# A change to a kernel

A Trainium2 kernel in raw Bass. Each change is traced through the code before it is run; then its result is given, and at the end why.

## The inputs

From the reference program:

~~~python
kernel_name = 'mk_metaformer_d4_conv_nhwc128_r4_2532b5'
~~~

The reference program's inputs, by name, type and shape:

~~~text
x: float32 [1, 128, 128, 32]
L0_conv_ln_in_w: float32 [32]
L0_conv_ln_in_b: float32 [32]
L0_conv_Wga: float32 [32, 32]
L0_conv_bga: float32 [32]
L0_conv_Wla: float32 [32, 32]
L0_conv_bla: float32 [32]
L0_conv_Wgb: float32 [32, 32]
L0_conv_bgb: float32 [32]
L0_conv_Wlb: float32 [32, 32]
L0_conv_blb: float32 [32]
L0_conv_ln_o_w: float32 [32]
L0_conv_ln_o_b: float32 [32]
L0_conv_Wgo: float32 [32, 32]
L0_conv_bgo: float32 [32]
L0_conv_Wlo: float32 [32, 32]
L0_conv_blo: float32 [32]
L0_ffn_gate_w: float32 [16, 32]
L0_ffn_gate_b: float32 [16]
L0_ffn_weight1: float32 [16, 33, 128]
L0_ffn_weight2: float32 [16, 129, 32]
L1_conv_mask: float32 [1, 128, 128]
L1_conv_w_ap: float32 [32, 32]
L1_conv_b_ap: float32 [32]
L1_conv_w_ag: float32 [32, 32]
L1_conv_b_ag: float32 [32]
L1_conv_w_bp: float32 [32, 32]
L1_conv_b_bp: float32 [32]
L1_conv_w_bg: float32 [32, 32]
L1_conv_b_bg: float32 [32]
L1_conv_w_g: float32 [32, 32]
L1_conv_b_g: float32 [32]
L1_conv_w_z: float32 [32, 32]
L1_conv_b_z: float32 [32]
L1_conv_ln_in_w: float32 [32]
L1_conv_ln_in_b: float32 [32]
L1_conv_ln_out_w: float32 [32]
L1_conv_ln_out_b: float32 [32]
L1_ffn_W: float32 [32, 32]
L1_ffn_V: float32 [32, 32]
L1_ffn_gamma: float32 [32]
L1_ffn_beta: float32 [32]
L2_conv_W: float32 [9, 32, 32]
L2_ffn_W: float32 [32, 32]
L2_ffn_V: float32 [32, 32]
L2_ffn_gamma: float32 [32]
L2_ffn_beta: float32 [32]
L3_conv_norm_g: float32 [32]
L3_conv_norm_b: float32 [32]
L3_conv_w1: float32 [32, 64]
L3_conv_b1: float32 [64]
L3_conv_w2: float32 [32, 64]
L3_conv_b2: float32 [64]
L3_conv_wg: float32 [32, 32]
L3_conv_bg: float32 [32]
L3_conv_onorm_g: float32 [32]
L3_conv_onorm_b: float32 [32]
L3_conv_wo: float32 [32, 32]
L3_conv_bo: float32 [32]
L3_ffn_router_w: float32 [32, 8]
L3_ffn_router_b: float32 [8]
L3_ffn_expert_w: float32 [8, 32, 32]
L3_ffn_expert_b: float32 [8, 32]
~~~

## The kernel

This version passes the check below. Parts that the changes do not touch are left out, as marked.

~~~python
from contextlib import ExitStack
import concourse.bass as bass
from concourse import mybir
from concourse.alu_op_type import AluOpType as ALU
F32 = mybir.dt.float32
I32 = mybir.dt.int32
BF16 = mybir.dt.bfloat16
ACT = mybir.ActivationFunctionType
AX = mybir.AxisListType
N = 128
C = 32
G, S = 4, 32
NC = N * C
GC = G * C
BANK = 512
Q = 8
LAG = 2
LOADS = 4
SQ = S // Q
E0, K0, H0 = 16, 8, 128
SEG = N // E0
SEGI = N // SEG
# ... lines 23 to 25 left out
HALF_ROWS = G * C // 2
# ... lines 27 to 36 left out
STREAM_ORDER = ((0, 1), (1, 0))
ROWCH = N // CHUNK
ROWS_S = ROWCH // STREAMS
GENERAL_ROUNDS = G * NCH - 1
GENERAL_SCANS = ROWCH - 1
# ... lines 42 to 54 stand in the diff
    [(f"{l}_w", 160) for l in ("L0", "L1", "L3")] + [(f"{l}_wo", 32) for l in ("L0", "L1", "L3")]
    + [(f"{l}_{v}", 1) for l in ("L0", "L1", "L3") for v in ("lnw", "lnb", "low", "lob")]
    + [("gate", E0), ("gate_b", 1), ("conv", TAPS * C)]
    + [(f"{l}_{v}", n) for l in ("R1", "R2") for v, n in (("W", C), ("VT", C), ("gamma", 1), ("beta", 1))]
    + [("router", E3), ("expert", E3 * C)]
# ... lines 60 to 70 left out
class Stage:
    def __init__(self, name, src, dst, scratch, eps, e2):
        self.name, self.s, self.at = name, {}, {}
        self.src, self.dst, self.scratch = src, dst, scratch
        self.eps, self.e2 = eps, e2
        self.ready = None
# ... lines 77 to 82 stand in the diff
        def sb(name, shape, dt=F32):
            return ctx.enter_context(nc.sbuf_tensor(name, shape, dt))
        def sem(name):
            return ctx.enter_context(nc.semaphore(name))
        XR = sb("x_rows", [N, NC])
        XC = sb("x_cols", [N, NC])
        Z = sb("z", [N, NC])
# ... lines 90 to 93 left out
        GATE = sb("gate", [N, NC])
        SIG = sb("sig", [N, SLOTS, 2 * GC])
        TMP = sb("tmp", [N, 2, 2 * BANK])
# ... lines 97 to 99 left out
        stats = sb("stats", [N, 4, N])
        moments = sb("moments", [N, Q, SQ * G, 3])
        ident = sb("ident", [N, N])
        d32 = sb("d32", [N, C])
        d16 = sb("d16", [N, E0])
        e16 = sb("e16", [E0, SEG, E0])
# ... lines 106 to 111 stand in the diff
        shift = sb("shift", [N, N])
        eps = sb("eps", [N, 4])
        onesf = sb("onesf", [1, N])
        warm_out = sb("warm_out", [1, 32])
        wp = {l: sb(f"wp_{l}", [GC, 2, 5 * C]) for l in TRIS}
# ... lines 117 to 121 left out
        last = sb("last", [C, G, C])
        gate_cent = sb("gate_cent", [GC, E0])
# ... lines 124 to 126 left out
        def bank(b, cols=BANK, n=1):
            return PSUM[:, b * BANK:b * BANK + (n - 1) * BANK + cols]
        def blocks(t):
            return t[:, 0:NC].rearrange("p (g s c) -> p g s c", g=G, s=S)
        def pcol(name, rows=GC):
            a, n = PAR[name]
            return par[0:rows, a:a + n]
# ... lines 134 to 141 left out
        const_pool = sem("const_pool")
        const_dve = sem("const_dve")
        const_act = sem("const_act")
        X_LOADED = [[(x_in[q * LOADS // Q], 16 * G)] for q in range(Q)]
# ... lines 146 to 156 stand in the diff
        }
        shared = {}
        def stage(name, kinds, own="", src=None, dst=None, scratch=None, eps=0, e2=0.0):
            L = Stage(name, src, dst, scratch, eps, e2)
            for kind in kinds.split():
                if kind not in shared:
                    shared[kind] = [0, {}]
                    for word in families[kind].split():
                        shared[kind][1][word.split(":")[0]] = sem(f"{kind}_{word.split(':')[0]}")
                before, sems = shared[kind]
                shared[kind][0] += 1
                for word in families[kind].split():
                    key, n = word.split(":")
                    L.s[key], L.at[key] = sems[key], before * int(n)
            for key in own.split():
                L.s[key], L.at[key] = sem(f"{name}_{key}"), 0
            return L
        def wait_all(eng, levels):
# ... lines 175 to 191 stand in the diff
        t0.ready = X_LOADED
        f0.ready = x_chunks(t0)
        t1.ready = [[(f0.s["done"], min(2 * (q % 4) + 2 + SEGI * (q // 4), SEGI // 2))] for q in range(Q)]
        r1.ready = x_chunks(t1)
        v1.ready = x_done(r1)
        sc.ready = [turned(v1)] * Q
        v2.ready = x_done(sc)
        r2.ready = [turned(v2)] * Q
        t3.ready = x_chunks(r2)
        f3.ready = x_chunks(t3)
        for L in (t0, t1, t3, f3):
# ... lines 203 to 208 stand in the diff
        def ln_parts():
            return [stats[:, k, :].rearrange("p (q s g) -> p q s g", q=Q, g=G) for k in (0, 3)]
        def ln_moment(q, k):
            return moments[:, q, :, k].rearrange("p (s g) -> p s g", g=G)
        def over_c(t):
            return t.unsqueeze(3).to_broadcast([N, SQ, G, C])
        def by_block(t):
            return t[:, 0:NC].rearrange("p (s g c) -> p s g c", g=G, s=S)
        LN_STEPS = Q + LAG
        def last_channel(L):
            return C - 1 if "one" in L.s else C
        def ln_dve_step(dve, L, u):
            X4 = by_block(L.src) if L is sc else blocks(L.src).rearrange("p g s c -> p s g c")
            Z4 = by_block(Z)
            STD, RSTD = ln_parts()
            q, before = u, u - 1
            if 0 <= q < Q:
                wait_all(dve, L.ready[q])
                for s in range(SQ):
                    for g in range(0, G, 2):
                        k = s * G + g
                        m = dve.bn_stats(moments[:, q, k:k + 2, :].rearrange("p k m -> p (k m)"),
                                         X4[:, SQ * q + s, g:g + 2, :].rearrange("p g c -> p c g"))
                m.then_inc(L.s["moments"], 1)
            if 0 <= before < Q:
# ... lines 234 to 245 stand in the diff
            if 0 <= q < Q:
                act.wait_ge(L.s["moments"], L.at["moments"] + q + 1)
                act.activation(STD[:, q], ln_moment(q, 2), ACT.Sqrt, bias=eps[:, L.eps:L.eps + 1],
                               scale=(1.0 + L.e2) / C).then_inc(L.s["std"], 1)
                if q == Q - 1 and L.function is not None:
                    warm_table(act, L.function)
            q = u - LAG
            if 0 <= q < Q:
# ... lines 254 to 257 left out
                if L is r1 or L is r2:
                    dst = ZTIME[:, :, 4 * q:4 * q + 4].rearrange("p n s -> p s n")
                act.activation(dst, bank(q % 2).rearrange("p (s n) -> p s n", s=4), ACT.Copy).then_inc(L.s["zt"], 1)
        def ln_pool_step(pool, L, u):
# ... lines 262 to 274 stand in the diff
                                   RSTD[:, q].unsqueeze(3).to_broadcast([N, SQ, G, c]), ALU.mult).then_inc(L.s["z"], 1)
        def ln_dve(dve, L):
            for u in range(LN_STEPS):
                ln_dve_step(dve, L, u)
# ... lines 279 to 293 left out
        def turn_pe(pe, L, b, src, ps="zt_ps", act="zt_act", dve="zt_dve"):
            if b >= 2:
                pe.wait_ge(L.s[dve if b % 2 else act], L.at[dve if b % 2 else act] + b // 2)
            for k in range(4):
                m = pe.transpose(bank(b % 2)[:, k * N:(k + 1) * N], src(4 * b + k), ident[:, :])
            m.then_inc(L.s[ps], 1)
        def turn_copy(eng, L, b, dst, done, ps="zt_ps"):
            eng.wait_ge(L.s[ps], L.at[ps] + b + 1)
            if b % 2:
                eng.tensor_copy(dst, bank(b % 2)).then_inc(L.s[done], 1)
            else:
                eng.activation(dst, bank(b % 2), ACT.Copy).then_inc(L.s[done], 1)
        AS_FREED = [6, 7, 2, 3, 4, 5]
        def wait_output_read(pe, L, b):
            T = L.outputs_of
            if T is not None and b % 2 == 0 and b < 6:
                pe.wait_ge(T.s["o_mul"], T.at["o_mul"] + S // 4 - 2 + b // 2)
# ... lines 311 to 317 stand in the diff
                pe.wait_ge(L.s["zt"], L.at["zt"] + b - 1)
            for k in range(4):
                m = pe.transpose(bank(b % 2)[:, k * N:(k + 1) * N], block_of(Z)(4 * b + k), ident[:, :])
            m.then_inc(L.s["zt_ps"], 1)
# ... lines 322 to 324 left out
        def consts_pool(pool):
# ... lines 326 to 333 left out
            for k, v in enumerate((EPS_C * EPS, EPS, EPS_C)):
                pool.memset(eps[:, k:k + 1], v).then_inc(const_pool, 1)
            pool.memset(onesf[:, :], 1.0).then_inc(const_pool, 1)
            pool.memset(last[:, :, 0:C - 1], 0.0).then_inc(const_pool, 1)
            pool.memset(last[:, :, C - 1:], 1.0).then_inc(const_pool, 1)
            pool.memset(gw[:, :, :], 0.0).then_inc(const_pool, 1)
        def consts_dve(dve):
            dve.wait_ge(const_pool, POOL_CONSTS)
            i3 = ident[:, :]
            dve.tensor_reduce(d32[:, :], i3.rearrange("p (g c) -> p c g", g=G), AX.X, ALU.add).then_inc(const_dve, 1)
            dve.tensor_reduce(m4[:, :], i3.rearrange("p (g c) -> p g c", g=G), AX.X, ALU.add).then_inc(const_dve, 1)
            dve.tensor_reduce(d16[:, :], i3.rearrange("p (s e) -> p e s", e=E0), AX.X, ALU.add).then_inc(const_dve, 1)
            dve.tensor_reduce(m8[:, :], i3.rearrange("p (s e) -> p s e", e=E0), AX.X, ALU.add).then_inc(const_dve, 1)
            dve.wait_ge(const_dve, 4)
            g_c = [N, G, C]
            dve.tensor_scalar(cent[:, :].rearrange("p (g c) -> p g c", g=G), m4[:, :].unsqueeze(2).to_broadcast(g_c),
                              -1.0 / C, None, ALU.mult).then_inc(const_dve, 1)
            dve.wait_ge(const_dve, 5)
            dve.tensor_tensor(cent[:, :], cent[:, :], ident[:, :], ALU.add).then_inc(const_dve, 1)
            dve.tensor_scalar(same32[:, :, :], d32[:, :].unsqueeze(1).to_broadcast(g_c), 1.0 / G, None, ALU.mult)\
                .then_inc(const_dve, 1)
            dve.tensor_copy(same16[:, :, :], d16[:, :].unsqueeze(1).to_broadcast([N, SEG, E0])).then_inc(const_dve, 1)
            dve.tensor_copy(e16[:, :, :], d16[0:E0, :].unsqueeze(1).to_broadcast([E0, SEG, E0])).then_inc(const_dve, 1)
            dve.tensor_scalar(fold[:, :].rearrange("p (g c) -> p g c", g=G), m4[:, :].unsqueeze(2).to_broadcast(g_c),
                              d32[:, C - 1:C], -1.0, ALU.mult, ALU.mult).then_inc(const_dve, 1)
# ... lines 359 to 364 stand in the diff
                pe.matmul(out, lnb_at, w0, start=False, stop=False)
            return pe.matmul(out, last[0:1, :, :], b, start=False, stop=True)
        def by_groups(w, k):
            shape = [GC, k, G, C]
            return w.rearrange("p (k c) -> p k c", k=k).unsqueeze(2).to_broadcast(shape), \
                m4[:, :].unsqueeze(1).unsqueeze(3).to_broadcast(shape)
        TRI_W = 4
        def tri_weights1_dve(dve, L):
# ... lines 373 to 375 left out
            dve.tensor_scalar(lnb_at[l][:, :], last[:, :, :].rearrange("p g c -> p (g c)"), pcol(f"{l}_lnb", C), None,
                              ALU.mult).then_inc(sm, 1)
            dve.wait_ge(sm, L.at["w_half"] + 2)
            dve.tensor_tensor(wotmp[l][:, 0:GC].rearrange("p (g c) -> p g c", g=G),
                              wotmp[l][:, GC:].unsqueeze(1).to_broadcast([GC, G, C]),
                              m4[:, :].unsqueeze(2).to_broadcast([GC, G, C]), ALU.mult).then_inc(sm, 1)
        def tri_weights2_dve(dve, L):
            l, sm = L.name, L.s["w_dve"]
            dve.wait_ge(L.s["w_pe"], L.at["w_pe"] + 1)
            dve.wait_ge(const_dve, DVE_CONSTS)
            dve.tensor_tensor(wp[l][:, :, :], bank(L.wbank)[:, 0:5 * C].unsqueeze(1).to_broadcast([GC, 2, 5 * C]),
                              m2[:, :].unsqueeze(2).to_broadcast([GC, 2, 5 * C]), ALU.mult).then_inc(sm, 1)
# ... lines 388 to 390 left out
            if L is t0:
                dve.tensor_copy(gate_cent[:, :], bank(L.wbank)[:, 320:320 + E0]).then_inc(f0.s["w_gate"], 1)
        def tri_weights_pe(pe, L):
            l = L.name
            pe.wait_ge(const_dve, DVE_CONSTS)
# ... lines 396 to 402 left out
            fold_biases(pe, bank(L.wbank)[:, 0:5 * C], scaled[l][:, :], prow(f"{l}_b"), lnb_at[l][:, :], pcol(f"{l}_w", C))\
                .then_inc(L.s["w_pe"], 1)
        TRI_LN = 5
        KB = [2, 3, 4, 5]
# ... lines 407 to 412 left out
        def tri_pe(pe, L):
            l = L.name
            def project(s):
# ... lines 416 to 418 left out
                for h in range(2):
                    rows = slice(h * HALF_ROWS, (h + 1) * HALF_ROWS)
# ... lines 421 to 450 left out
            def out_project(b):
# ... lines 452 to 454 left out
                for k in range(4):
                    for h in range(2):
                        rows = slice(h * HALF_ROWS, (h + 1) * HALF_ROWS)
# ... lines 458 to 474 left out
        def k_copy(eng, L, b):
            eng.wait_ge(L.s["k_ps"], L.at["k_ps"] + b + 1)
            out = Z[:, :].rearrange("p (s g c) -> p c g s", g=G, c=C)[:, 4 * b:4 * b + 4]
            src = bank(KB[b % 4]).rearrange("p (c g s) -> p c g s", c=4, g=G)
# ... lines 479 to 482 left out
        def tri_act(act, L, after):
# ... lines 484 to 497 left out
            def out_square(b):
                act.wait_ge(L.s["o_ps"], L.at["o_ps"] + b + 1)
                act.activation(SQR[:, b * BANK:(b + 1) * BANK].rearrange("p (s h f) -> p h s f", s=4, h=2),
                               o_bank(b)[:, :, :, 1, :], ACT.Square).then_inc(L.s["o_sq"], 1)
            def out_deviation(b):
                act.wait_ge(L.s["o_sum"], L.at["o_sum"] + b + 1)
                act.activation(stats[:, 0, 16 * b:16 * b + 16], stats[:, 2, 16 * b:16 * b + 16], ACT.Sqrt,
                               bias=eps[:, 1:2], scale=1.0 / C).then_inc(L.s["o_std"], 1)
# ... lines 506 to 517 left out
        def gate_bias(eng, L, b):
            cols = slice(b * BANK, (b + 1) * BANK)
            eng.wait_ge(L.s["gate"], L.at["gate"] + 4 * b + 4)
            eng.tensor_tensor(L.scratch[:, cols].rearrange("p (n c) -> p n c", c=C),
                              GATE[:, cols].rearrange("p (n c) -> p n c", c=C),
                              bo[L.name][:, :].unsqueeze(1).to_broadcast([N, 16, C]), ALU.mult)\
                .then_inc(L.s["xg"], 1)
        def add_x(eng, L, b):
            x = L.scratch[:, b * BANK:(b + 1) * BANK].rearrange("p (s g c) -> p s g c", s=4, g=G)
            eng.wait_ge(L.s["xg"], L.at["xg"] + b + 1)
            eng.tensor_tensor(x, x, blocks(L.src)[:, :, 4 * b:4 * b + 4, :].rearrange("p g s c -> p s g c"), ALU.add)\
                .then_inc(L.s["xb"], 1)
        def masked_product(dve, s):
            for g in range(G):
                w = slice(g * 2 * C, (g + 1) * 2 * C)
                m = dve.scalar_tensor_tensor(out=to_ab(s)[:, g, :], in0=slot(s)[:, g // 2, g % 2, 2 * C:4 * C],
# ... lines 534 to 539 stand in the diff
                sig = SIG[:, s % SLOTS, :].rearrange("p (h g w) -> p h g w", h=2, g=2)
                if L is t1:
                    masked_product(dve, s)
                else:
                    dve.tensor_tensor(to_ab(s).rearrange("p (h g) w -> p h g w", h=2), slot(s)[:, :, :, 2 * C:4 * C], sig,
                                      ALU.mult).then_inc(L.s["lin"], 1)
            if L is t0:
                for b in range(1, C // 4, 2):
                    turn_copy(dve, L, b, BT[:, 4 * b:4 * b + 4, :], "bt_dve", "bt_ps")
                    if b == 5:
                        tri_weights1_dve(dve, t1)
                tri_weights1_dve(dve, t3)
            for b in range(1, C // 4, 2):
                k_copy(dve, L, b)
                if L is t0 and b == 1:
                    rec_weights1_dve(dve, r1)
                if L is t0 and b == 3:
                    rec_weights1_dve(dve, r2)
            if L is t0:
                f0_weights_dve(dve)
            def out_sum(b):
                dve.wait_ge(L.s["o_sq"], L.at["o_sq"] + b + 1)
                dve.tensor_reduce(stats[:, 2, 16 * b:16 * b + 16],
                                  SQR[:, b * BANK:(b + 1) * BANK].rearrange("p (n c) -> p n c", c=C), AX.X, ALU.add)\
                    .then_inc(L.s["o_sum"], 1)
# ... lines 565 to 572 stand in the diff
                                  o_bank(b)[:, :, :, 0, :],
                                  GATE[:, b * BANK:(b + 1) * BANK].rearrange("p (s h f) -> p h s f", s=4, h=2), ALU.mult)\
                    .then_inc(L.s["o_mul"], 1)
            for t in range(TRI_LN + LN_STEPS if after else S // 4 + 4):
                if 4 <= t < S // 4 + 4:
# ... lines 578 to 583 stand in the diff
                    ln_dve_step(dve, after, t - TRI_LN)
        def tri_pool(pool, L, after):
            X4 = blocks(L.src)
            XB = L.scratch
            pool.wait_ge(L.s["w_dve"], L.at["w_dve"] + TRI_W)
            for b in range(S // 4):
                gate_bias(pool, L, b)
                add_x(pool, L, b)
# ... lines 592 to 602 stand in the diff
                    pool.tensor_tensor(X4[:, :, 4 * b:4 * b + 4, :].rearrange("p g s c -> p s g c"),
                                       XB[:, b * BANK:(b + 1) * BANK].rearrange("p (s g c) -> p s g c", s=4, g=G),
                                       TMP[:, b % 2, 0:BANK].rearrange("p (s g c) -> p s g c", s=4, g=G), ALU.add)\
                        .then_inc(L.s["done"], 1)
                if after:
                    ln_pool_step(pool, after, t - TRI_LN)
        def turn_x_pe(pe, V):
            src = V.src[:, :].rearrange("p (n c) -> p c n", c=C)
            wait_all(pe, V.ready)
            for b in range(C // 4):
                if b >= 4:
                    pe.wait_ge(V.s["dve" if b % 2 else "act"], V.at["dve" if b % 2 else "act"] + b // 2 - 1)
                for k in range(4):
                    m = pe.transpose(bank(b % 4)[:, k * N:(k + 1) * N], src[:, 4 * b + k, :], ident[:, :])
                m.then_inc(V.s["ps"], 1)
        def turn_x_copy(eng, V, odd):
            dst = V.dst[:, :].rearrange("p (n c) -> p c n", c=C)
            for b in range(odd, C // 4, 2):
                eng.wait_ge(V.s["ps"], V.at["ps"] + b + 1)
                src = bank(b % 4).rearrange("p (c n) -> p c n", c=4)
                if odd:
                    eng.tensor_copy(dst[:, 4 * b:4 * b + 4, :], src).then_inc(V.s["dve"], 1)
                else:
                    eng.activation(dst[:, 4 * b:4 * b + 4, :], src, ACT.Copy).then_inc(V.s["act"], 1)
        LOG = AB[:, 0:SEGT + K0]
        REPL = AB[:, SEGT + K0:2 * (SEGT + K0)]
# ... lines 629 to 635 stand in the diff
        small = sb("small", [N, 16])
        pool32 = sb("pool32", [N, C])
        pool_g = sb("pool_g", [N, G, C])
        w1 = sb("w1", [GC, E0 // G, H0])
        w1_bias = sb("w1_bias", [E0, H0])
        w2 = sb("w2", [H0, E0, C])
        w2l = sb("w2l", [C, E0])
        hid = sb("hid", [N, E0])
        pooled = sb("pooled", [GC, E0 // G, G])
        o2 = sb("o2", [C, SEG, E0])
        outm = sb("outm", [N, SEG, C])
        def f0_weights_dve(dve):
            v = gw[:, :, :].rearrange("p q (b r e) -> p q b r e", b=G, r=2)
            dve.wait_ge(f0.s["w_gate"], f0.at["w_gate"] + 1)
            for q in range(2):
                dve.tensor_tensor(v[:, q, :, q, :], gate_cent[:, :].unsqueeze(1).to_broadcast([GC, G, E0]),
                                  m4[:, :].unsqueeze(2).to_broadcast([GC, G, E0]), ALU.mult).then_inc(f0.s["w_dve"], 1)
        def f0_pe(pe):
            L = f0
            pe.wait_ge(L.s["w_dve"], L.at["w_dve"] + 2)
            for b in range(-1, S // 4):
                if b + 1 < S // 4:
                    turn_z_pe(pe, L, b + 1)
                if b >= 0:
# ... lines 660 to 663 left out
                    if q == 1:
                        m.then_inc(L.s["lg_ps"], 1)
            tri_weights_pe(pe, t1)
            pe.wait_ge(L.s["top"], L.at["top"] + 1)
            for s in range(SEG):
# ... lines 669 to 685 stand in the diff
                if b >= 2:
                    pe.wait_ge(L.s["wt_dve" if b % 2 else "wt_act"], L.at["wt_dve" if b % 2 else "wt_act"] + b // 2)
                for k in range(4):
                    i = 4 * b + k
                    m = pe.transpose(bank(2 + b % 2)[:, k * N:(k + 1) * N], WGT[:, i * N:(i + 1) * N], ident[:, :])
                m.then_inc(L.s["wt_ps"], 1)
                if b == 1:
                    pe.wait_ge(L.s["esum"], L.at["esum"] + 1)
                    pe.matmul(bank(6)[:, 256:257], same16[:, :, :], small[:, 4:5], start=True, stop=True)\
                        .then_inc(L.s["tot_ps"], 1)
                if b >= 1:
                    pool_rows(b - 1)
            pool_rows(SEGI // 4 - 1).then_inc(L.s["pool_ps"], 1)
            pe.wait_ge(L.s["pl"], L.at["pl"] + 4)
            pe.matmul(bank(6)[:, 264:264 + E0], pool_g[:, :, :], d16[:, :], start=True, stop=True).then_inc(L.s["plt_ps"], 1)
# ... lines 701 to 710 left out
            m.then_inc(L.s["o_ps"], 1)
# ... lines 712 to 714 left out
            for V, count in ((t1, TRI_W), (t3, TRI_W), (f3, 2), (r1, 1), (r2, 1)):
                pe.wait_ge(V.s["w_dve"], V.at["w_dve"] + count)
            for b in range(SEGI // 2):
                if b >= 4:
                    pe.wait_ge(L.s["done"], L.at["done"] + b - 3)
# ... lines 720 to 724 left out
        def f0_act(act):
            L = f0
            for b in range(4):
                act.wait_ge(L.s["lg_ps"], L.at["lg_ps"] + b + 1)
                act.activation(LOG[:, b * BANK:(b + 1) * BANK], bank(AS_FREED[b]), ACT.Identity, bias=pcol("gate_b"))\
                    .then_inc(L.s["lg_act"], 1)
# ... lines 731 to 745 left out
        def f0_dve(dve):
# ... lines 747 to 753 left out
            dve.tensor_scalar(small[:, 0:1], top[:, 0, 0:1], -1.0, None, ALU.mult).then_inc(L.s["neg"], 1)
            dve.wait_ge(L.s["pad"], L.at["pad"] + 1)
            dve.wait_ge(L.s["cand_ps"], L.at["cand_ps"] + 1)
            nk = SEG * K0
            dve.tensor_copy(cand[:, 0, 0:nk], bank(6)[0:E0, 0:nk]).then_inc(L.s["cand"], 1)
            dve.wait_ge(L.s["cand"], L.at["cand"] + 1)
            dve.max(cand[:, 1, 0:K0], cand[:, 0, 0:nk]).then_inc(L.s["fin"], 1)
            dve.wait_ge(L.s["fin"], L.at["fin"] + 1)
            dve.match_replace(out=cand[:, 2, 0:nk], in_to_replace=cand[:, 1, 0:K0], in_values=cand[:, 0, 0:nk],
                              imm_value=-3.0 * FAR).then_inc(L.s["fin"], 1)
            dve.wait_ge(L.s["fin"], L.at["fin"] + 2)
            dve.tensor_tensor(cand[:, 3, 0:nk], cand[:, 2, 0:nk], cand[:, 0, 0:nk], ALU.not_equal).then_inc(L.s["fin"], 1)
            dve.tensor_copy(cand[:, 3, nk:nk + 1], cand[:, 1, 0:1]).then_inc(L.s["fin"], 1)
            dve.wait_ge(L.s["mk_ps"], L.at["mk_ps"] + 1)
            seg = TMP[:, 1, 0:nk].rearrange("p (s k) -> p s k", s=SEG)
            dve.tensor_tensor(seg, bank(7, nk).rearrange("p (s k) -> p s k", s=SEG),
                              m8[:, :].unsqueeze(2).to_broadcast([N, SEG, K0]), ALU.mult).then_inc(L.s["mk"], 1)
            dve.tensor_copy(small[:, 6:7], bank(7)[:, nk:nk + 1]).then_inc(L.s["mk"], 1)
            dve.wait_ge(L.s["mk"], L.at["mk"] + 1)
            dve.tensor_reduce(top[:, 1, :], seg.rearrange("p s k -> p k s"), AX.X, ALU.add).then_inc(L.s["sel"], 1)
            dve.wait_ge(L.s["sel"], L.at["sel"] + 1)
            dve.tensor_tensor(top[:, 2, :], top[:, 1, :], top[:, 0, :], ALU.mult).then_inc(L.s["sel"], 1)
            dve.tensor_scalar(top[:, 3, :], top[:, 1, :], -1.0, FAR, ALU.add, ALU.mult).then_inc(L.s["sel"], 1)
            dve.wait_ge(L.s["sel"], L.at["sel"] + 3)
            dve.tensor_tensor(top[:, 4, :], top[:, 2, :], top[:, 3, :], ALU.add).then_inc(L.s["sel"], 1)
            dve.wait_ge(L.s["sel"], L.at["sel"] + 4)
            dve.match_replace(out=REPL, in_to_replace=top[:, 4, :], in_values=LOG, imm_value=-3.0 * FAR)\
                .then_inc(L.s["sel"], 1)
            dve.wait_ge(L.s["sel"], L.at["sel"] + 5)
            dve.wait_ge(L.s["exp"], L.at["exp"] + 1)
# ... lines 784 to 787 left out
            dve.wait_ge(L.s["exp"], L.at["exp"] + 2)
            dve.tensor_tensor(small[:, 4:5], small[:, 1:2], small[:, 3:4], ALU.mult).then_inc(L.s["esum"], 1)
            for b in range(1, SEGI // 4, 2):
                dve.wait_ge(L.s["wt_ps"], L.at["wt_ps"] + b + 1)
                dve.tensor_copy(WT[:, 4 * b:4 * b + 4, :], bank(2 + b % 2)).then_inc(L.s["wt_dve"], 1)
                if b == 1:
                    dve.wait_ge(L.s["tot_ps"], L.at["tot_ps"] + 1)
                    dve.reciprocal(small[:, 2:3], bank(6)[:, 256:257]).then_inc(L.s["tot"], 1)
                    dve.wait_ge(L.s["tot"], L.at["tot"] + 1)
                    dve.tensor_tensor(small[:, 5:6], small[:, 2:3], small[:, 3:4], ALU.mult).then_inc(L.s["tot"], 1)
                    later_weights_dve(dve)
# ... lines 799 to 807 stand in the diff
            dve.tensor_reduce(small[:, 7:8], pool32[:, :], AX.X, ALU.add).then_inc(L.s["pl"], 1)
            dve.wait_ge(L.s["pl"], L.at["pl"] + 3)
            dve.tensor_scalar(pool_g[:, :, :], pool32[:, :].unsqueeze(1).to_broadcast([N, G, C]), float(C), small[:, 7:8],
                              ALU.mult, ALU.subtract).then_inc(L.s["pl"], 1)
            dve.wait_ge(L.s["plt_ps"], L.at["plt_ps"] + 1)
            dve.scalar_tensor_tensor(out=pooled[:, :, :],
                                     in0=bank(6)[:, 264:264 + E0].rearrange("p (k r) -> p k r", r=G), scalar=1.0 / C,
                                     in1=m4[:, :].unsqueeze(1).to_broadcast([GC, E0 // G, G]), op0=ALU.mult, op1=ALU.mult)\
                .then_inc(L.s["plt"], 1)
            dve.wait_ge(L.s["o_ps"], L.at["o_ps"] + 1)
            dve.tensor_tensor(o2[:, :, :], bank(6)[0:C, 320:320 + E0].unsqueeze(1).to_broadcast([C, SEG, E0]),
                              w2l[:, :].unsqueeze(1).to_broadcast([C, SEG, E0]), ALU.add).then_inc(L.s["plt"], 1)
# ... lines 820 to 824 left out
            for b in range(SEGI // 2):
# ... lines 826 to 830 left out
                i.then_inc(L.s["done"], 1)
# ... lines 832 to 847 left out
        for L in (r1, r2):
# ... lines 849 to 866 left out
        def rec_weights_pe(pe, L):
            pe.wait_ge(L.s["w_half"], L.at["w_half"] + 2)
            pe.transpose(bank(L.wbank)[:, L.wcol:L.wcol + GC], rec_w[L.name]["wbd"][:, :], ident[:, :])\
                .then_inc(L.s["w_pe"], 1)
# ... lines 871 to 877 left out
        def rec_pe(pe, L):
# ... lines 879 to 927 left out
            with pe.If(differs != 0):
                with pe.Fori(0, GENERAL_ROUNDS) as r:
                    for h in range(STREAMS):
                        pe.wait_ge(L.s[f"g_y{h}"], r * CHUNK + (L.at[f"g_y{h}"] + 1))
                    pe.matmul(bank(4, 1), shift[:, :], Y[:, N, S - 1:], start=True, stop=True)\
                        .then_inc(L.s["g_edge_ps"], 1)
                    with pe.Fori(0, CHUNK // 2) as pair:
                        for k in range(2):
                            for h in range(STREAMS):
                                if k == h == 0:
                                    pe.wait_ge(L.s["g_edge"], r * 2 + (L.at["g_edge"] + 2))
                                _, recur = rec_step(pe, L, pair * 2 + k, k, h)
                                pe.wait_ge(L.s[f"g_y{h}"], r * CHUNK + pair * 2 + (L.at[f"g_y{h}"] + k + 1))
                                recur().then_inc(L.s["g_ps"], 1)
# ... lines 942 to 945 left out
                m.then_inc(L.s["g_turned"], 1)
            for b in range(4, S // 4):
                pe.wait_ge(L.s["done"], L.at["done"] + b - 3)
                turn_y(b).then_inc(L.s["y_ps"], 1)
        def rec_act(act, L):
            act.wait_ge(L.s["bnc"], L.at["bnc"] + 1)
            act.activation(mv[:, 6:7], mv[:, 5:6], ACT.Sqrt, bias=eps[:, 1:2]).then_inc(L.s["std1"], 1)
# ... lines 953 to 955 left out
            for r, (first, steps, before) in enumerate(ROUNDS):
                for k in range(steps):
                    for n, h in enumerate(STREAM_ORDER[r]):
                        act.wait_ge(L.s["step_ps"], L.at["step_ps"] + 2 * (before + k) + n + 1)
# ... lines 960 to 965 left out
            with act.If(differs != 0):
                with act.Fori(0, GENERAL_ROUNDS) as r:
                    with act.Fori(0, CHUNK // 2) as pair:
                        for k in range(2):
                            for h in range(STREAMS):
                                act.wait_ge(L.s["g_ps"], r * (2 * CHUNK) + pair * 4 + (L.at["g_ps"] + 2 * k + h + 1))
# ... lines 972 to 978 stand in the diff
            dve.wait_ge(L.s["chk_ps"], L.at["chk_ps"] + 1)
            dve.tensor_reduce(flag_f[:, :], differences, AX.X, ALU.max).then_inc(L.s["flag"], 1)
            dve.wait_ge(L.s["flag"], L.at["flag"] + 1)
            dve.tensor_scalar(flag_i[:, :], flag_f[:, :], bound, None, ALU.is_gt).then_inc(L.s["flag"], 1)
        def rec_dve(dve, L, after):
# ... lines 984 to 991 left out
            dve.tensor_tensor(mv[:, 2:3], mv[:, 0:1], bank(6, 1), ALU.subtract).then_inc(L.s["bn"], 1)
# ... lines 993 to 995 left out
            dve.tensor_tensor(mv[:, 4:5], mv[:, 3:4], mv[:, 1:2], ALU.add).then_inc(L.s["bn"], 1)
# ... lines 997 to 1005 left out
            dve.tensor_tensor(mv[:, 9:10], pcol(f"{L.name}_beta"), mv[:, 11:12], ALU.subtract).then_inc(L.s["bnw"], 1)
# ... lines 1007 to 1016 left out
            dve.tensor_tensor(moved[:, 1:, :], inner, old[:, :, :], ALU.subtract).then_inc(L.s["chk"], 1)
            dve.tensor_tensor(moved[:, 0, 1:], Y[:, N, 0:S - 1], Y[:, 0, 1:], ALU.subtract).then_inc(L.s["chk"], 1)
            dve.wait_ge(L.s["edge_ps"], L.at["edge_ps"] + 2)
            dve.tensor_tensor(moved[:, 0, 0:1], bank(0, 1), Y[:, 0, 0:1], ALU.subtract).then_inc(L.s["chk"], 1)
# ... lines 1021 to 1031 left out
                    dve.tensor_copy(Y[:, 0, 0:1], bank(4, 1)).then_inc(L.s["g_edge"], 1)
                    dve.tensor_copy(Y[:, 0, 1:], Y[:, N, 0:S - 1]).then_inc(L.s["g_edge"], 1)
                dve.wait_ge(L.s["g_turned"], L.at["g_turned"] + 1)
            X4 = blocks(XC)
# ... lines 1036 to 1176 left out
                dve.tensor_tensor(x, x, bank(4 + b % 4), ALU.add).then_inc(L.s["done"], 1)
        wr = sb("wr", [GC, G, E3])
        we = sb("we", [GC, 2, E3 * C])
        rank = sb("rank", [N, E3], BF16)
# ... lines 1181 to 1201 left out
        def f3_weights_dve(dve):
            L = f3
            dve.wait_ge(L.s["w_pe"], L.at["w_pe"] + 1)
            src = bank(L.wbank)
# ... lines 1206 to 1213 left out
        def f3_pe(pe):
# ... lines 1215 to 1232 left out
            def expert(s):
                if s >= 2:
                    pe.wait_ge(L.s["e_mul"], L.at["e_mul"] + s - 1)
                if s % 2:
                    for q in range(2):
                        for h in range(2):
                            rows = slice(h * HALF_ROWS, (h + 1) * HALF_ROWS)
                            m = pe.matmul(bank(4 + h)[:, q * E3 * C:(q + 1) * E3 * C], ZT[rows, s, :], we[rows, q, :],
                                          start=True, stop=True)
                else:
                    for g in range(G):
                        rows = slice(g * C, (g + 1) * C)
# ... lines 1245 to 1273 left out
        def f3_dve(dve):
# ... lines 1275 to 1289 left out
                    dve.tensor_tensor(DIF, M1, M2, ALU.subtract).then_inc(L.s["diff"], 1)
# ... lines 1291 to 1302 left out
            def weigh(s):
                dve.wait_ge(L.s["e_ps"], L.at["e_ps"] + s + 1)
                if s >= 4:
                    dve.wait_ge(L.s["e_half"], L.at["e_half"] + s - 3)
                dve.tensor_tensor(WEIGHED[:, s % 4, :].rearrange("p (e g c) -> p e g c", e=E3, g=G), f3_out(s),
                                  wts[:, s].unsqueeze(3).to_broadcast([N, E3, G, C]), ALU.mult).then_inc(L.s["e_mul"], 1)
            def add_pair(j):
                dve.wait_ge(L.s["e_sum"], L.at["e_sum"] + j + 1)
                dve.tensor_tensor(pair_x(j), pair_x(j), bank(6 + j % 2, 2 * GC).rearrange("p (s g c) -> p s g c", s=2, g=G),
                                  ALU.add).then_inc(L.s["done"], 1)
# ... lines 1313 to 1317 left out
            dve.wait_ge(L.s["e_mul"], L.at["e_mul"] + S)
            half_sum(dve, S - 1, "e_last")
            dve.wait_ge(L.s["e_last"], L.at["e_last"] + 1)
# ... lines 1321 to 1325 left out
        def half_sum(eng, s, done="e_half"):
            halves = WEIGHED[:, s % 4, :].rearrange("p (a e f) -> p a e f", a=2, f=GC)
            eng.tensor_tensor(HALVES[:, s // 2 % 4, :, s % 2, :], halves[:, 0], halves[:, 1], ALU.add)\
                .then_inc(f3.s[done], 1)
        def quarter_sum(eng, j, done="e_quart"):
            halves = HALVES[:, j % 4, :, 1, :]
            eng.tensor_tensor(halves[:, 0:2], halves[:, 0:2], halves[:, 2:4], ALU.add).then_inc(f3.s[done], 1)
        def f3_pool(pool):
            L = f3
            pool.wait_ge(L.s["sg"], L.at["sg"] + 1)
            pool.tensor_tensor(RT[5], RT[1], W1S.unsqueeze(2).to_broadcast([N, N, E3]), ALU.mult).then_inc(L.s["hot"], 1)
            for s in range(S - 1):
                pool.wait_ge(L.s["e_mul"], L.at["e_mul"] + s + 1)
                if s >= 8:
                    pool.wait_ge(L.s["e_sum"], L.at["e_sum"] + s // 2 - 3)
                half_sum(pool, s)
                if s % 2:
                    pool.wait_ge(L.s["e_half"], L.at["e_half"] + s + 1)
                    quarter_sum(pool, s // 2)
        for L, b, col in ((t0, 2, 0), (t1, 0, 0), (t3, 1, 0), (f3, 4, 0), (r1, 5, 0), (r2, 5, GC)):
            L.wbank, L.wcol = b, col
# ... lines 1347 to 1354 stand in the diff
            f3_weights_dve(dve)
            rec_weights2_dve(dve, r1)
            rec_weights2_dve(dve, r2)
        block = ctx.enter_context(nc.Block())
        @block.sync
        def _(sp):
            XC4, D4 = blocks(XC), x_d.rearrange("(g s) j c -> j g s c", g=G)
            for q in range(LOADS):
# ... lines 1363 to 1365 left out
                r = slice(q * S // LOADS, (q + 1) * S // LOADS)
# ... lines 1367 to 1369 left out
            for r in range(G):
                sp.dma_start(w1[r * C:(r + 1) * C, :, :], w1_d[0:C, r:E0:G, :]).then_inc(par_in, 16)
# ... lines 1372 to 1375 left out
            for b in range(S // 4):
                sp.wait_ge(f3.s["done"], f3.at["done"] + 2 * b + 2)
# ... lines 1378 to 1450 left out
def packed(inputs, np):
    def col(a, rows=N):
# ... lines 1453 to 1456 left out
    L0, L1, L3, F0, F3 = "L0_conv_", "L1_conv_", "L3_conv_", "L0_ffn_", "L3_ffn_"
# ... lines 1458 to 1471 left out
    rows = [i[L0 + n] for n in ("bga", "bgb", "bla", "blb", "bgo")]
# ... lines 1473 to 1499 left out
~~~

## The check

Each version is built for the chip and then run in the instruction-level simulator with its race detector on. The run must end, and the outputs must be finite and agree with the reference within bounds. A version can fail by a data race, a semaphore race, a deadlock, NaN or inf, wrong values, a read of memory that it has not written, or a refusal by the build. The simulator fills memory that was never written with NaN and refuses most reads of bytes that still belong to an earlier tile.

## Change 1, to the kernel above

~~~diff
--- before.py
+++ after.py
@@ -42,13 +42,14 @@
 EPS, EPS_C = 1e-5, 1e-6
 TRIS = ("L0", "L1", "L3")
 POOL_CONSTS = 11
-DVE_CONSTS = 12
+DVE_CONSTS = 13
 PAR_FIRST = 16 * 2
 PAR_LOADS = 16 * (3 + G + 1)
 SCAN_COPIES = 36
 FAR = 1.0e30
 FIXED_TOL = 2.0 ** -22
 SCAN_TOL = 2.0 * FIXED_TOL
+DVE_SCALES = ((0, 3, 6), (0, 3, 6), (0,))
 PAR = {}
 _at = 0
 for _name, _count in (
@@ -77,6 +78,7 @@
         self.function = None
         self.banks_free = []
         self.outputs_of = None
+        self.dve_scales = ()
         self.wbank = self.wcol = 0
 def build(nc, x_d, par_d, row_d, mask_d, w1_d, w2_d, w2l_d, out_d):
     with ExitStack() as ctx:
@@ -106,6 +108,7 @@
         m4 = sb("m4", [N, G])
         m2 = sb("m2", [N, 2])
         m8 = sb("m8", [N, SEG])
+        odd_even = sb("odd_even", [N, 2])
         cent = sb("cent", [GC, GC])
         same32 = sb("same32", [N, G, C])
         same16 = sb("same16", [N, SEG, E0])
@@ -146,11 +149,12 @@
         families = {
             "norm": "moments:8 std:8 rstd:8 centred:8 z:8",
             "scale": "moments:8 std:8 rstd:8 z:8",
+            "last": "z_dve:1",
             "turn": "zt_ps:8 zt:8",
             "weights": "w_half:4 w_dve:4 w_pe:1",
             "ones": "one:8",
             "tri": "zt_ps:8 zt:8 proj:32 sig:32 gate:32 lin:32 k_ps:8 k_act:4 k_dve:4 kt_ps:8 kt:8"
-                   " o_ps:8 o_sq:8 o_sum:8 o_std:8 o_rstd:8 o_rg:8 o_mul:8 xg:8 xb:8 done:8",
+                   " o_ps:8 o_sq:8 o_sum:8 o_std:8 o_rstd:8 o_rg:8 o_rg_dve:8 o_mul:8 xg:8 xb:8 done:8",
             "turn_x": "ps:8 act:4 dve:4",
             "rec": "w_sum:1 w_cent:1 w_half:2 w_dve:1 w_pe:1 wx_ps:8 wx:8 bn:4 bnc:2 bn_ps:3 std1:1 bnw:5 step_ps:56 step_y0:29 step_y1:29 edge_ps:2"
                    " edge:3 chk:4 chk_ps:1 flag:2 y_ps:8 done:8",
@@ -175,17 +179,17 @@
             for s, v in levels:
                 eng.wait_ge(s, v)
         t0 = stage("L0", "norm weights ones tri", "bt_ps bt_act bt_dve", src=XC, scratch=XR, eps=0, e2=EPS)
-        f0 = stage("F0", "scale turn", "w_gate w_dve lg_ps lg_act pad best top neg cand_ps cand fin mk_ps mk sel exp esum tot_ps tot w wt_ps"
+        f0 = stage("F0", "scale last turn", "w_gate w_dve lg_ps lg_act pad best top neg cand_ps cand fin mk_ps mk sel exp esum tot_ps tot w wt_ps"
                    " wt_act wt_dve pool_ps pl plt_ps plt h_ps h o_ps outm_ps outm y_ps done", src=XC, eps=1, e2=0.0)
         t1 = stage("L1", "norm weights ones tri", src=XC, scratch=XR, eps=0, e2=EPS)
-        r1 = stage("R1", "scale turn rec", "g_ps g_y0 g_y1 g_edge_ps g_edge g_turned", src=XC, eps=1, e2=0.0)
+        r1 = stage("R1", "scale last turn rec", "g_ps g_y0 g_y1 g_edge_ps g_edge g_turned", src=XC, eps=1, e2=0.0)
         v1 = stage("V1", "turn_x", src=XC, dst=XR)
         sc = stage("SC", "norm turn", "pads w_dve w_pool conv row0 row1 kept size chk chk_ps flag g_conv g_row0 g_row1 g_turned"
                    " y_ps done", src=XR, eps=2, e2=0.0)
         v2 = stage("V2", "turn_x", src=XR, dst=XC)
         r2 = stage("R2", "scale turn rec", "g_ps g_y0 g_y1 g_edge_ps g_edge g_turned", src=XC, eps=1, e2=0.0)
         t3 = stage("L3", "norm weights ones tri", src=XC, scratch=XR, eps=0, e2=EPS)
-        f3 = stage("F3", "norm ones turn", "w_dve w_pe rank hot rt_ps top diff sg e_ps e_mul e_half e_last e_quart e_sum done", src=XC, eps=1, e2=0.0)
+        f3 = stage("F3", "norm last ones turn", "w_dve w_pe rank hot rt_ps top diff sg e_ps e_mul e_half e_last e_quart e_sum done", src=XC, eps=1, e2=0.0)
         x_done = lambda L: [(L.s["done"], L.at["done"] + S // 4)]
         x_chunks = lambda L: [[(L.s["done"], L.at["done"] + q + 1)] for q in range(Q)]
         turned = lambda L: [(L.s["act"], L.at["act"] + 4), (L.s["dve"], L.at["dve"] + 4)]
@@ -203,6 +207,13 @@
             L.function = ACT.Sigmoid
         f0.function = ACT.Exp
         f0.outputs_of, r1.outputs_of = t0, t1
+        for L, blocks_of_dve in zip((t0, t1, t3), DVE_SCALES):
+            L.dve_scales = blocks_of_dve
+        t1.at["o_rg_dve"] = len(t0.dve_scales)
+        t3.at["o_rg_dve"] = t1.at["o_rg_dve"] + len(t1.dve_scales)
+        for L in (t1, t3):
+            L.at["o_rg"] -= L.at["o_rg_dve"]
+        r1.at["z"], r2.at["z"] = f0.at["z"] + Q - 1, f0.at["z"] + 2 * (Q - 1)
         t3.banks_free = x_done(r2)
         f3.early_banks_free = [(t3.s["o_mul"], t3.at["o_mul"] + S // 4 - 2)]
         f3.banks_free = [(t3.s["o_mul"], t3.at["o_mul"] + S // 4)]
@@ -234,12 +245,20 @@
                 r, c = slice(SQ * before, SQ * u), last_channel(L)
                 dve.wait_ge(L.s["std"], L.at["std"] + before + 1)
                 dve.reciprocal(RSTD[:, before], STD[:, before]).then_inc(L.s["rstd"], 1)
-                if "centred" not in L.s:
-                    return
-                dve.wait_ge(L.s["moments"], L.at["moments"] + before + 1)
-                dve.tensor_tensor(Z4[:, r, :, 0:c], X4[:, r, :, 0:c],
-                                  ln_moment(before, 1).unsqueeze(3).to_broadcast([N, SQ, G, c]), ALU.subtract)\
-                    .then_inc(L.s["centred"], 1)
+                if "centred" in L.s:
+                    dve.wait_ge(L.s["moments"], L.at["moments"] + before + 1)
+                    dve.tensor_tensor(Z4[:, r, :, 0:c], X4[:, r, :, 0:c],
+                                      ln_moment(before, 1).unsqueeze(3).to_broadcast([N, SQ, G, c]), ALU.subtract)\
+                        .then_inc(L.s["centred"], 1)
+                if "z_dve" in L.s and before == Q - 1:
+                    values = X4
+                    dve.wait_ge(L.s["rstd"], L.at["rstd"] + Q)
+                    if "centred" in L.s:
+                        dve.wait_ge(L.s["centred"], L.at["centred"] + Q)
+                        values = Z4
+                    dve.tensor_tensor(Z4[:, r, :, 0:c], values[:, r, :, 0:c],
+                                      RSTD[:, before].unsqueeze(3).to_broadcast([N, SQ, G, c]), ALU.mult)\
+                        .then_inc(L.s["z_dve"], 1)
         def ln_act_step(act, L, u):
             STD, _ = ln_parts()
             q = u
@@ -262,13 +281,15 @@
             q = u - 1
             if 0 <= q < Q:
                 Z4, r, c = by_block(Z), slice(SQ * q, SQ * (q + 1)), last_channel(L)
+                if "one" in L.s:
+                    pool.memset(Z4[:, r, :, c:], 1.0).then_inc(L.s["one"], 1)
+                if "z_dve" in L.s and q == Q - 1:
+                    return
                 if "centred" in L.s:
                     pool.wait_ge(L.s["centred"], L.at["centred"] + q + 1)
                     values = Z4
                 else:
                     values = blocks(L.src).rearrange("p g s c -> p s g c")
-                if "one" in L.s:
-                    pool.memset(Z4[:, r, :, c:], 1.0).then_inc(L.s["one"], 1)
                 pool.wait_ge(L.s["rstd"], L.at["rstd"] + q + 1)
                 _, RSTD = ln_parts()
                 pool.tensor_tensor(Z4[:, r, :, 0:c], values[:, r, :, 0:c],
@@ -311,7 +332,10 @@
         def block_of(t):
             return lambda s: t[:, s * GC:(s + 1) * GC]
         def turn_z_pe(pe, L, b):
-            pe.wait_ge(L.s["z"], L.at["z"] + b + 1)
+            if "z_dve" in L.s and b == Q - 1:
+                pe.wait_ge(L.s["z_dve"], L.at["z_dve"] + 1)
+            else:
+                pe.wait_ge(L.s["z"], L.at["z"] + b + 1)
             if "one" in L.s:
                 pe.wait_ge(L.s["one"], L.at["one"] + b + 1)
             if b >= 2:
@@ -359,6 +383,8 @@
             dve.wait_ge(const_dve, 10)
             dve.tensor_tensor(fold[:, :], fold[:, :], ident[:, :], ALU.add).then_inc(const_dve, 1)
             dve.tensor_tensor(m2[:, :], m4[:, 0:2], m4[:, 2:4], ALU.add).then_inc(const_dve, 1)
+            dve.tensor_reduce(odd_even[:, :], m8[:, :].rearrange("p (q r) -> p r q", r=2), AX.X, ALU.add)\
+                .then_inc(const_dve, 1)
         def fold_biases(pe, out, w, b, lnb_at=None, w0=None):
             pe.matmul(out, fold[:, :], w, start=True, stop=False)
             if lnb_at is not None:
@@ -534,6 +560,16 @@
                                              scalar=mask[:, g * S + s:g * S + s + 1], in1=SIG[:, s % SLOTS, w],
                                              op0=ALU.mult, op1=ALU.mult)
             m.then_inc(t1.s["lin"], 1)
+        def scale_gate(eng, L, b, done):
+            g = GATE[:, b * BANK:(b + 1) * BANK].rearrange("p (n c) -> p n c", c=C)
+            eng.tensor_tensor(g, g, stats[:, 3, 16 * b:16 * b + 16].unsqueeze(2).to_broadcast([N, 16, C]),
+                              ALU.mult).then_inc(L.s[done], 1)
+        def wait_scaled(eng, L, b):
+            dve_scaled = [k for k in L.dve_scales if k <= b]
+            if b in L.dve_scales:
+                eng.wait_ge(L.s["o_rg_dve"], L.at["o_rg_dve"] + len(dve_scaled))
+            else:
+                eng.wait_ge(L.s["o_rg"], L.at["o_rg"] + b + 1 - len(dve_scaled))
         def tri_dve(dve, L, after):
             for s in range(S):
                 dve.wait_ge(L.s["sig"], L.at["sig"] + s + 1)
@@ -565,8 +601,11 @@
             def out_inverse(b):
                 dve.wait_ge(L.s["o_std"], L.at["o_std"] + b + 1)
                 dve.reciprocal(stats[:, 3, 16 * b:16 * b + 16], stats[:, 0, 16 * b:16 * b + 16]).then_inc(L.s["o_rstd"], 1)
+            def out_scale(b):
+                dve.wait_ge(L.s["o_rstd"], L.at["o_rstd"] + b + 1)
+                scale_gate(dve, L, b, "o_rg_dve")
             def out_gate(b):
-                dve.wait_ge(L.s["o_rg"], L.at["o_rg"] + b + 1)
+                wait_scaled(dve, L, b)
                 if b >= 2:
                     dve.wait_ge(L.s["done"], L.at["done"] + b - 1)
                 dve.tensor_tensor(TMP[:, b % 2, 0:BANK].rearrange("p (s h f) -> p h s f", s=4, h=2),
@@ -578,6 +617,8 @@
                     out_gate(t - 4)
                 if 3 <= t < S // 4 + 3:
                     out_inverse(t - 3)
+                    if t - 3 in L.dve_scales:
+                        out_scale(t - 3)
                 if 2 <= t < S // 4 + 2:
                     out_sum(t - 2)
                 if after:
@@ -592,11 +633,9 @@
             pool.wait_ge(L.s["xb"], L.at["xb"] + S // 4)
             for t in range(TRI_LN + LN_STEPS if after else S // 4 + 4):
                 b = t - 3
-                if 0 <= b < S // 4:
+                if 0 <= b < S // 4 and b not in L.dve_scales:
                     pool.wait_ge(L.s["o_rstd"], L.at["o_rstd"] + b + 1)
-                    g = GATE[:, b * BANK:(b + 1) * BANK].rearrange("p (n c) -> p n c", c=C)
-                    pool.tensor_tensor(g, g, stats[:, 3, 16 * b:16 * b + 16].unsqueeze(2).to_broadcast([N, 16, C]),
-                                       ALU.mult).then_inc(L.s["o_rg"], 1)
+                    scale_gate(pool, L, b, "o_rg")
                 b = t - 4
                 if 0 <= b < S // 4:
                     pool.wait_ge(L.s["o_mul"], L.at["o_mul"] + b + 1)
@@ -629,7 +668,7 @@
         PROB = SQR[:, 0:SEGT]
         WGT = SQR[:, SEGT:2 * SEGT]
         WT = GATE[:, 0:SEGI * N].rearrange("p (i f) -> p i f", i=SEGI)
-        PM = TMP[:, 0, 0:SEG * C].rearrange("p (s c) -> p s c", s=SEG)
+        PM = TMP[:, 0, 0:2 * C].rearrange("p (r c) -> p r c", r=2)
         best = sb("best", [N, 4 * K0])
         top = sb("top", [N, 6, K0])
         cand = sb("cand", [E0, 4, SEG * K0 + 1])
@@ -669,17 +708,22 @@
                 m = pe.matmul(bank(6)[0:E0, s * K0:(s + 1) * K0], ident[:, s * E0:(s + 1) * E0], top[:, 0, :],
                               start=True, stop=True)
             m.then_inc(L.s["cand_ps"], 1)
+            pe.wait_ge(L.s["lg_act"], L.at["lg_act"] + 4)
+            rec_weights_pe(pe, r1)
+            rec_weights_pe(pe, r2)
             pe.wait_ge(L.s["fin"], L.at["fin"] + 4)
             pe.matmul(bank(7)[:, 0:SEG * K0 + 1], e16[:, :, :], cand[:, 3, :], start=True, stop=True)\
                 .then_inc(L.s["mk_ps"], 1)
-            pe.wait_ge(L.s["lg_act"], L.at["lg_act"] + 4)
             later_weights_pe(pe)
             zi = Z[:, :].rearrange("p (r i g c) -> p i g r c", r=2, i=SEGI, g=G)
             def pool_rows(b):
                 name = "wt_dve" if b % 2 else "wt_act"
                 pe.wait_ge(L.s[name], L.at[name] + b // 2 + 1)
                 for i in range(4 * b, 4 * b + 4):
-                    m = pe.matmul(bank(7)[:, 128:128 + SEG * C], WT[:, i, :], zi[:, i], start=(i == 0), stop=(i == SEGI - 1))
+                    for q in range(SEG // 2):
+                        rows = slice(q * 2 * E0, (q + 1) * 2 * E0)
+                        m = pe.matmul(bank(7)[rows, 128:128 + 2 * C], WT[:, i, rows], zi[:, i, q],
+                                      start=(i == 0), stop=(i == SEGI - 1))
                 return m
             for b in range(SEGI // 4):
                 pe.wait_ge(L.s["w"], L.at["w"] + b + 1)
@@ -799,9 +843,9 @@
             dve.wait_ge(L.s["pool_ps"], L.at["pool_ps"] + 1)
             own = m8[:, :].unsqueeze(2).to_broadcast([N, SEG, C])
             dve.wait_ge(L.s["tot"], L.at["tot"] + 2)
-            dve.scalar_tensor_tensor(out=PM, in0=bank(7)[:, 128:128 + SEG * C].rearrange("p (s c) -> p s c", s=SEG),
-                                     scalar=small[:, 5:6], in1=own, op0=ALU.mult, op1=ALU.mult)\
-                .then_inc(L.s["pl"], 1)
+            dve.scalar_tensor_tensor(out=PM, in0=bank(7)[:, 128:128 + 2 * C].rearrange("p (r c) -> p r c", r=2),
+                                     scalar=small[:, 5:6], in1=odd_even[:, :].unsqueeze(2).to_broadcast([N, 2, C]),
+                                     op0=ALU.mult, op1=ALU.mult).then_inc(L.s["pl"], 1)
             dve.wait_ge(L.s["pl"], L.at["pl"] + 1)
             dve.tensor_reduce(pool32[:, :], PM.rearrange("p s c -> p c s"), AX.X, ALU.add).then_inc(L.s["pl"], 1)
             dve.wait_ge(L.s["pl"], L.at["pl"] + 2)
@@ -972,7 +1016,10 @@
                                 act.activation(chunks(Y, pair * 2 + (k + 1), h), bank(2 * h + k, NS), ACT.Sigmoid,
                                                bias=bias).then_inc(L.s[f"g_y{h}"], 1)
         def rec_pool(pool, L):
-            pool.wait_ge(L.s["z"], L.at["z"] + Q)
+            if "z_dve" in L.s:
+                pool.wait_ge(L.s["z_dve"], L.at["z_dve"] + 1)
+            else:
+                pool.wait_ge(L.s["z"], L.at["z"] + Q)
             for h in range(STREAMS):
                 pool.memset(chunks(Y, CHUNK - WARM, h), 0.0).then_inc(L.s[f"step_y{h}"], 1)
         def set_flag(dve, L, differences, bound):
@@ -1347,8 +1394,6 @@
         def later_weights_pe(pe):
             tri_weights_pe(pe, t3)
             f3_weights_pe(pe)
-            rec_weights_pe(pe, r1)
-            rec_weights_pe(pe, r2)
         def later_weights_dve(dve):
             tri_weights2_dve(dve, t1)
             tri_weights2_dve(dve, t3)
~~~

### Trace

**1. Hunks in order.**
- Constants: `DVE_CONSTS` 12→13; `DVE_SCALES`; `dve_scales` on each stage; new tensor `odd_even` [128,2].
- Families: new "last" (`z_dve:1`) for f0, r1, f3; `o_rg_dve:8` added to "tri".
- `at` offsets altered for `o_rg_dve`, `o_rg` and `z`.
- `ln_dve_step`: DVE does the last block's Z multiply for "last" stages.
- `ln_pool_step`: the memset of Z's constant channel moves ahead of the `centred` wait; Pool skips the multiply of q=7 in "last" stages.
- `turn_z_pe`, `rec_pool`: wait on `z_dve` for the last block.
- `consts_dve`: one reduce into `odd_even`.
- `scale_gate`, `wait_scaled`, `out_scale`: some GATE blocks are scaled on DVE.
- `PM` shrinks to 2·C columns; `pool_rows` uses four matmuls per i on bank 7, each on 32 partitions.
- `rec_weights_pe` for r1 and r2 moves earlier (bank 5).

**2. Constants.** The `const_dve` increments are 4 reduces, then cent 5 and 6, same32 7, same16 8, e16 9, fold 10, fold add 11, m2 12, odd_even 13. That agrees with `DVE_CONSTS = 13`. The new reduce reads `m8`, covered by `dve.wait_ge(const_dve, 4)` and later waits. With SEG=8, `"p (q r) -> p r q"` gives [128,2,4] reduced to [128,2]. Closed.

**3. Pooling.** Z's 4096 columns are r=2, i=16, g=4, c=32, so `zi[:, i, q]` is [128,2,32], 64 columns. `WT[:, i, rows]` is [128,32], covering segments 2q and 2q+1. The output rows 32q..32q+31 hold (r',e) against (r,c), and the wanted part is r=r'. `odd_even[p,r]` is the sum of m8[p,2q+r], which is 1 exactly when (p//16)%2 = r. The four accumulation groups share bank 7 but lie in four quadrants; the Trainium skill's PSUM page says groups in different quadrants of a bank are independent, so `start=(i == 0)` in quadrant 1 does not clear quadrant 0. PM, the multiply and the reduce are [128,2,32], [128,2,32] and [128,32,2]. `odd_even` is visible to DVE after `dve.wait_ge(const_dve, DVE_CONSTS)` in `tri_weights2_dve`. Closed.

**4. Semaphore offsets.** Pool now scales 5 blocks in t0 and 5 in t1. `t1.at["o_rg_dve"]` is 3 and t3's is 6; `o_rg` becomes 8−3=5 and 16−6=10, as the true totals. For t0, b=1: `wait_scaled` asks `o_rg` ≥ 1+1−1 = 1, Pool's first. For b=3 it asks `o_rg_dve` ≥ 2; for b=7, `o_rg` ≥ 8−3 = 5. Family "scale" `z`: f0 and r1 give 7 each, so r1 starts at 7 and r2 at 14. f3 is last in "norm", so its missing eighth `z` shifts nobody. `z_dve` offsets are 0, 1, 2. Closed.

**5. DVE scaling of GATE.** `scale_gate` overwrites `GATE[:, b*512:(b+1)*512]` in place. Who else reads those bytes? Pool's `gate_bias(b)` reads `GATE[:, cols]` into `L.scratch`. When both ran on Pool, `pool.wait_ge(L.s["xb"], L.at["xb"] + S // 4)` stood between them. Does anything order DVE behind Pool's read?
- b=6 at t=9 and b=3 at t=6 come after `out_gate(1)` at t=5, which waits `o_rg` ≥ 1. Pool gives that only after the `xb` wait of 8. Ordered.
- b=0 at t=3: the DVE has run `out_inverse(0)` and `out_sum(0..1)`. `out_scale(0)` waits only `o_rstd` ≥ 1, given by DVE itself. Behind it are `o_std` (ACT), `o_sum` (DVE), `o_sq` (ACT), `o_ps` (PE). In the printed lines `xg` and `xb` are waited on only by Pool. `out_gate(0)` now waits `o_rg_dve`, also DVE's own.

So on the printed lines the write of GATE block 0 is unordered against Pool's read of it in t0, t1 and t3. Pool's read needs only `gate` ≥ 4 and `w_dve`, so it usually comes early, but no semaphore says so. Parts of the ACT and PE bodies are left out; a wait on `xg` or `xb` there is not visible.

**6. The moved memset.** `pool.memset(Z4[:, r, :, c:], 1.0)` now runs before `pool.wait_ge(L.s["centred"], ...)`. That wait carried the order behind the earlier stage's readers of Z, since `centred` follows DVE's `wait_all(dve, L.ready[q])`. Does another order remain? Before t3 the Pool runs r2's part: `rec_pool` waits `z` ≥ 14+8, Pool's own increments, and memsets a part of Y. PE's `turn_z_pe` for r2 reads `block_of(Z)(4 * b + k)`, all 32 channels, after those same `z` values. Then t3's u=1 step on Pool does the memset of channel 31 in block 0 with no printed wait for PE's transposes. An early memset would put 1.0 into channel 31 of r2's normalised values.

Before t1 the same question arises with f0: `pool_rows` reads `zi` from Z late in f0, while t1's first Pool memset waits neither on `f0.s["done"]` nor on `centred`. Pool's f0 work is left out, so an order there cannot be excluded.

For f3, Pool interleaves with t3 at t≥6 behind `o_mul` waits, well after the key transposes have fed the products; that one looks covered.

**7. DVE last-block multiply.** `values = X4` for f0 and r1; `rstd` ≥ Q is waited on before reading `RSTD[:, 7]`. For f3 `centred` ≥ Q is waited on before the in-place multiply of Z4. `turn_z_pe` for b=7 waits `z_dve`; `one` is still waited on separately. For f0 and r1, the write of Z block 7 follows the moments of block 7, whose `ready` is the previous stage's output. Closed.

**8. Moved recurrent weights.** `pe.wait_ge(L.s["lg_act"], ... + 4)` still precedes the writes to bank 5, columns 0:128 and 128:256. `rec_weights_pe` waits `w_half`, given in t0's `tri_dve`. Order r1 then r2 is kept, and `later_weights_pe` no longer repeats them. No cycle: nothing they wait for depends on `fin`. Closed.

**9. Weighing.** Counts, pooling arithmetic and offsets hold, so a deadlock is not forecast. Two unordered accesses stand out: DVE's in-place write of GATE block 0 against Pool's `gate_bias(0)`, met first in t0, and Pool's memset of Z ahead of `centred` against the earlier stage's PE reads. The Trainium skill's overview says engines run in parallel and synchronise only through semaphores, so likely timing does not close either. The first depends on no schedule for a happens-before detector; the second could also corrupt values. Forecast: a data race, with GATE block 0 first, tempered only by left-out lines.

Verdict before the run: it fails with a data race (chance of passing: 10 in 100).

### Result

The version failed with a data race.

~~~text
RaceCondition: Single-core race (core 0)
WRITE(gate) without proper synchronization with prior op READ(gate) which is Pool instruction #78, but this WRITE is only synchronized with Pool instructions through #40.
Prior Instruction I-220 :  PL TensorTensor wait:S[tri_gate]>=4 out=[dt.float32@x_rows_set:[[4096, 128], [1, 512]]] in=[dt.float32@gate_set:[[4096, 128], [1, 512]], dt.float32@bo_L0_set:[[32, 128], [0, 16], [1, 32]]] op=AluOpType.mult  update:S[tri_xg]++1
Current Instruction I-2205 : DVE TensorTensor wait:S[tri_o_rstd]>=1 out=[dt.float32@gate_set:[[4096, 128], [1, 512]]] in=[dt.float32@gate_set:[[4096, 128], [1, 512]], dt.float32@stats_set+384:[[512, 128], [1, 16], [0, 32]]] op=AluOpType.mult  update:S[tri_o_rg_dve]++1
~~~

## Trying a fix

Step 5 found it: I-2205 is `out_scale(0)` writing `gate`, I-220 (Pool #78) is `gate_bias(0)` reading it, signalled by `tri_xg`; DVE is synchronised with Pool only through #40. `out_scale` must wait for `xg`. Step 6's memset likewise needs its `centred` wait back.

~~~diff
--- before.py
+++ after.py
@@ -282,8 +282,4 @@
             if 0 <= q < Q:
                 Z4, r, c = by_block(Z), slice(SQ * q, SQ * (q + 1)), last_channel(L)
-                if "one" in L.s:
-                    pool.memset(Z4[:, r, :, c:], 1.0).then_inc(L.s["one"], 1)
-                if "z_dve" in L.s and q == Q - 1:
-                    return
                 if "centred" in L.s:
                     pool.wait_ge(L.s["centred"], L.at["centred"] + q + 1)
@@ -291,4 +287,8 @@
                 else:
                     values = blocks(L.src).rearrange("p g s c -> p s g c")
+                if "one" in L.s:
+                    pool.memset(Z4[:, r, :, c:], 1.0).then_inc(L.s["one"], 1)
+                if "z_dve" in L.s and q == Q - 1:
+                    return
                 pool.wait_ge(L.s["rstd"], L.at["rstd"] + q + 1)
                 _, RSTD = ln_parts()
@@ -603,4 +603,5 @@
                 dve.reciprocal(stats[:, 3, 16 * b:16 * b + 16], stats[:, 0, 16 * b:16 * b + 16]).then_inc(L.s["o_rstd"], 1)
             def out_scale(b):
+                dve.wait_ge(L.s["xg"], L.at["xg"] + b + 1)
                 dve.wait_ge(L.s["o_rstd"], L.at["o_rstd"] + b + 1)
                 scale_gate(dve, L, b, "o_rg_dve")
~~~

`xg` reaches `b + 1` only when Pool's read of GATE block `b` has ended, and `gate_bias` needs nothing from `out_scale`, so no cycle arises. With `centred` first, the memset again follows the earlier readers of Z, while f3's block 7 still gives its eighth `one`. No count changes, and DVE's block 7 multiply touches other channels than the memset. The remaining risk is a later race in left-out lines, behind the stage where the first run stopped. Chance of passing: 84 in 100.

The patched version passed the check.

The run confirms that the patched version has no reported race or wrong value; it was not run on a chip. The `xg` wait cures the fault and keeps the scaling on DVE; for blocks 3 and 6 it repeats an order that step 5 already found. The memset hunk is not proven, since no run tested it alone: "needs its `centred` wait back" is a precaution. It gives up the memset's overlap with the wait for `centred`.

## Why change 1 failed

An in-place write must be ordered behind every earlier read of its bytes, whichever engine made the read. Before the change the scaling of GATE stood on Pool, behind `pool.wait_ge(L.s["xb"], L.at["xb"] + S // 4)`, and each `add_x` waits on `xg`; that placed it after every `gate_bias`.

On a chip the engines run in parallel and order only through semaphores, as the Trainium skill's overview states, so the hazard is real. Pool's read has a lighter wait and likely finishes first; no run shown produced wrong values.

The trace in hindsight. The forecast was right, and step 5 decided it. The message settles its doubt about left-out ACT and PE bodies for t0: no ordering there reached the read. For t1 and t3 the missing order was not shown by a run, since the failing run stopped in t0.

Step 6's memset doubt is not settled. The patched version restores the `centred` wait before the memset together with the other wait, so its pass does not show whether the moved memset was a fault. The f0-to-t1 part rested on left-out Pool lines, and the cover for f3 was a judgement without a full trace. One detail of step 5 is false: at t=3 `out_scale(0)` comes before `out_sum(1)`, so only `out_sum(0)` has run by then; the finding does not depend on it.

To carry over. When an in-place write moves from one engine to another, list the earlier readers of those bytes on every engine and check that the write on its new engine is ordered behind each of them, since the old engine's program order and waits do not move with the write. The order may come from a wait on a semaphore that the reader increments, or through a chain of other waits, as it does for blocks 3 and 6.
